# A change to a kernel

A Trainium2 kernel in Tile for eight cores. Each change is traced through the code before it is run; then its result is given, and at the end why.

## The inputs

From the reference program:

~~~python
kernel_name = 'mk_conv_preact_d2_conv_nchw256_d268d0'
~~~

The reference program's inputs, by name, type and shape, before any split over the cores:

~~~text
x: bfloat16 [32, 256, 32, 32]
L0_conv_weight: bfloat16 [256, 256, 3, 3]
L0_conv_bias: bfloat16 [256]
L1_conv_w1: bfloat16 [64, 256]
L1_conv_bn_gamma: bfloat16 [64]
L1_conv_bn_beta: bfloat16 [64]
L1_conv_bn_mean: bfloat16 [64]
L1_conv_bn_var: bfloat16 [64]
L1_conv_w2: bfloat16 [784, 64]
L1_conv_b2: bfloat16 [784]
~~~

## The kernel

This version passes the check below.

~~~python
import numpy as np
import concourse.bass as bass
from concourse import mybir
from concourse import replica_groups as RG
from concourse.dve_ops import TENSOR_ADD_SAT
from concourse.libnrt import PhysicalAddress
BF = mybir.dt.bfloat16
F16 = mybir.dt.float16
F32 = mybir.dt.float32
AF = mybir.ActivationFunctionType
ALU = mybir.AluOpType
NI = 4
HW = 1024
RB, CB = 11, 4
NW = RB * CB
PS = 24
Q = 126
FMAX = 65504.0
def input_shard_spec():
    return {"x": (("core_a", "core_b", "hbm"), None, None, None)}
def weave(*streams):
    steps = [(p, n, g) for n, (g, ps) in enumerate(st for st in streams if st) for p in ps]
    for _, _, g in sorted(steps, key=lambda e: (e[0], e[1])):
        next(g, None)
def kernel(tc, ins, outs):
    nc = tc.nc
    out = outs[0]
    x = ins["x"]
    gmat = np.zeros((128, 128), np.float32)
    for c in range(128):
        gmat[c, (c // 8) * 8:(c // 8) * 8 + 8] = 1.0 / 8.0
    par = (np.arange(128) // 16) % 2
    const = np.concatenate([gmat, (par == 0)[:, None], (par == 1)[:, None], np.eye(128)], axis=1).astype(np.float32)
    const_d = nc.inline_tensor(const)
    with tc.tile_pool(name="land", bufs=1, space=bass.MemoryType.DRAM) as dpool, \
            tc.sbuf_pool(name="persist", bufs=1) as pp, \
            tc.sbuf_pool(name="work", bufs=2) as wk, \
            tc.psum_pool(name="ps_cv", bufs=2) as ps_cv, \
            tc.psum_pool(name="ps_gen", bufs=4) as ps_gen, \
            tc.psum_pool(name="ps_c", bufs=1) as ps_c:
        land = [dpool.tile([8, 256, HW], BF, name=f"land{i}") for i in range(NI)]
        xt = [pp.tile([128, 2, HW], BF, name=f"x{i}") for i in range(NI)]
        with tc.collective(replica_groups=[list(range(8))], shared_outs=[l[:] for l in land], sems=2 * NI + 2) as cc:
            def xload(i):
                nc.scalar.dma_start(out=xt[i][:], in_=x[i].rearrange("(h c) y w -> c h (y w)", h=2))
            cst = pp.tile([128, 258], F32, name="cst")
            wpool_cm = tc.sbuf_pool(name="wload", bufs=1)
            wpool = wpool_cm.__enter__()
            wraw = [wpool.tile([128, 2304], BF, name=f"wraw{i}") for i in range(2)]
            wq = [wpool.tile([128, 2304], F16, name=f"wq{i}") for i in range(2)]
            wv = ins["L0_conv_weight"]
            for h in range(2):
                nc.sync.dma_start(out=xt[0][:, h, :], in_=x[0, 128 * h:128 * h + 128].rearrange("c y w -> c (y w)"))
            nc.scalar.dma_start(out=cst[:], in_=const_d[:])
            for oh in range(2):
                nc.sync.dma_start(out=wraw[oh][:], in_=wv[oh * 128:(oh + 1) * 128].rearrange("o c i j -> o (c i j)"))
            w1raw = pp.tile([128, 256], BF, name="w1raw")
            w2raw = pp.tile([98, 8, 128], BF, name="w2raw")
            b2raw = pp.tile([16, 49], BF, name="b2raw")
            cbb = pp.tile([128, 2], BF, name="cbb")
            bnb = pp.tile([128, 4], BF, name="bnb")
            ae = [pp.tile([128, 2, 34, 2, 17], F16, name=f"ae{i}") for i in range(2)]
            V = [pp.tile([128, 2, 4, 34, 16], F16, name=f"V{i}") for i in range(2)]
            zpad = [pp.tile([128, 2, CB, 39, 14], BF, name=f"zpad{i}") for i in range(2)]
            yt = [pp.tile([128, CB, 33, 8], BF, name=f"yt{i}") for i in range(2)]
            wp = pp.tile([128, 16, 168], BF, name="wp")
            bp = pp.tile([16, 168], BF, name="bp")
            xw = [pp.tile([128, 3, 4, CB, 128], BF, name=f"xw{k}") for k in range(2)]
            with nc.allow_non_contiguous_dma(reason="small parameter loads"):
                nc.sync.dma_start(out=cbb[:], in_=ins["L0_conv_bias"].rearrange("(h c) -> c h", h=2))
                for d in range(2):
                    nc.sync.dma_start(out=w2raw[:, :, 64 * d:64 * d + 64],
                                      in_=ins["L1_conv_w2"].rearrange("(t r) o -> r t o", r=98))
                    nc.sync.dma_start(out=w1raw[64 * d:64 * d + 64, :], in_=ins["L1_conv_w1"][:, :])
                for d in range(2):
                    for n, nm in enumerate(("bn_gamma", "bn_beta", "bn_mean", "bn_var")):
                        nc.sync.dma_start(out=bnb[64 * d:64 * d + 64, n:n + 1],
                                          in_=ins["L1_conv_" + nm].rearrange("(c o) -> c o", o=1))
                nc.sync.dma_start(out=b2raw[:], in_=ins["L1_conv_b2"].rearrange("(g k) -> g k", g=16))
            for k in range(2):
                for r in (0, 33):
                    nc.gpsimd.memset(ae[k][:, :, r], 0.0)
                nc.gpsimd.memset(ae[k][:, :, 1:33, 1, 0:1], 0.0)
                nc.gpsimd.memset(ae[k][:, :, 1:33, 0, 0:1], 0.0)
                nc.gpsimd.memset(ae[k][:, :, 1:33, :, 16:17], 0.0)
            nc.gpsimd.memset(wp[:], 0.0)
            nc.gpsimd.memset(bp[:], 0.0)
            for k in range(2):
                for h in range(2):
                    nc.gpsimd.memset(zpad[k][:, h, :, 0:3], 0.0)
                    nc.gpsimd.memset(zpad[k][:, h, :, 35:39], 0.0)
                    nc.gpsimd.memset(zpad[k][:, h, 0, 3:35, 0:3], 0.0)
                    nc.gpsimd.memset(zpad[k][:, h, 3, 3:35, 11:14], 0.0)
                nc.gpsimd.memset(yt[k][:, :, 32, :], 0.0)
                nc.gpsimd.memset(xw[k][64:128, 1, 3], 0.0)
            gm = cst[:, 0:128]
            m0, m1 = cst[:, 128:129], cst[:, 129:130]
            idf = cst[:, 130:258]
            warmw = pp.tile([128, 512], BF, name="warmw")
            nc.vector.memset(warmw[:], 0.0)
            eps = pp.tile([128, 2], F32, name="eps")
            nc.vector.memset(eps[:, 0:1], 1e-5)
            nc.vector.memset(eps[:, 1:2], 0.25e-5)
            warm = pp.tile([128, 1], F32, name="warm")
            nc.scalar.activation(warm[:], eps[:, 0:1], AF.Sqrt)
            ident = pp.tile([128, 128], BF, name="ident")
            nc.vector.tensor_copy(ident[:], idf)
            idq = {}
            for v in (0.5, 0.25, -0.25):
                idq[v] = pp.tile([128, 128], F16, name=f"idq{len(idq)}")
                nc.vector.tensor_scalar(idq[v][:], idf, v, None, ALU.mult)
            cbias = pp.tile([128, 2], F32, name="cbias")
            def stats(src, tag, var_scale, eps_col, sc):
                st = wk.tile([128, 2, 2, 6], F32, name="st" + tag)
                mv = wk.tile([128, 2, 2], F32, name="mv" + tag)
                for h in range(2):
                    for k in range(2):
                        nc.vector.bn_stats(st[:, h, k, :], src[:, h, 512 * k:512 * k + 512])
                    yield
                for h in range(2):
                    nc.vector.bn_aggr(mv[:, h, :], st[:, h, :, :])
                sq = wk.tile([128, 2], F32, name="sq" + tag)
                nc.vector.tensor_tensor(sq[:], mv[:, :, 0], mv[:, :, 0], ALU.mult)
                nc.vector.tensor_tensor(mv[:, :, 1], mv[:, :, 1], sq[:], ALU.add)
                yield
                ps = ps_gen.tile([128, 512], F32, name="gen")
                nc.tensor.matmul(ps[:, 0:4], gm, mv[:].rearrange("p h s -> p (h s)"), start=True, stop=True)
                yield
                gv = wk.tile([128, 2, 2], F32, name="gv" + tag)
                nc.vector.tensor_copy(gv[:].rearrange("p h s -> p (h s)"), ps[:, 0:4])
                nc.vector.tensor_tensor(sq[:], gv[:, :, 0], gv[:, :, 0], ALU.mult)
                nc.vector.tensor_tensor(sq[:], gv[:, :, 1], sq[:], ALU.subtract)
                nc.vector.tensor_scalar(sq[:], sq[:], 0.0, None, ALU.max)
                nc.scalar.activation(sq[:], sq[:], AF.Sqrt, bias=eps[:, eps_col:eps_col + 1], scale=var_scale)
                yield
                nc.vector.reciprocal(sc[:, :, 0], sq[:])
                nc.vector.scalar_tensor_tensor(sc[:, :, 1], gv[:, :, 0], -1.0, sc[:, :, 0], ALU.mult, ALU.mult)
                yield
            U = [pp.tile([128, 24, 128], F16, name=f"U{oh}") for oh in range(2)]
            TAPS = (((0, 0.5),), ((0, 0.25), (1, 0.25), (2, 0.25)), ((0, 0.25), (1, -0.25), (2, 0.25)), ((2, 0.5),))
            combos = [(k, ch, i) for k in range(4) for ch in range(2) for i in range(3)]
            def clip_steps(oh):
                for q in range(2):
                    sl = slice(1152 * q, 1152 * q + 1152)
                    nc.vector.tensor_scalar(wq[oh][:, sl], wraw[oh][:, sl], FMAX, -FMAX, ALU.min, ALU.max)
            def prep_conv_w(oh):
                wvw = wq[oh][:].rearrange("o (c t) -> o c t", t=9)
                for n0 in range(0, 24, 4):
                    ps = ps_gen.tile([128, 4, 128], F32, name="gen")
                    for u in range(4):
                        k, ch, i = combos[n0 + u]
                        for m, (j, v) in enumerate(TAPS[k]):
                            nc.tensor.matmul(ps[:, u, :], wvw[:, ch * 128:ch * 128 + 128, 3 * i + j], idq[v][:],
                                             start=(m == 0), stop=(m == len(TAPS[k]) - 1))
                    if (n0 // 4) % 2:
                        nc.vector.tensor_copy(U[oh][:, n0:n0 + 4, :], ps[:])
                    else:
                        nc.scalar.copy(U[oh][:, n0:n0 + 4, :], ps[:])
                    yield
            w1T = pp.tile([128, 2, 128], BF, name="w1T")
            bnsc = pp.tile([128, 2], F32, name="bnsc")
            ab = pp.tile([Q, 16, PS], BF, name="ab")
            def prep_involution():
                ps = ps_gen.tile([128, 4, 256], BF, name="gen")
                for h in range(2):
                    nc.tensor.transpose(ps[:, 0, h * 128:h * 128 + 128], w1raw[:, h * 128:h * 128 + 128], ident[:])
                nc.vector.tensor_copy(w1T[:].rearrange("p h o -> p (h o)"), ps[:, 0, :])
                yield
                ps = ps_gen.tile([128, 1024], BF, name="gen")
                for t in range(8):
                    nc.tensor.transpose(ps[:, 98 * t:98 * t + 98], w2raw[:, t, :], ident[0:98, 0:98])
                nc.vector.tensor_copy(wp[:].rearrange("p g (a b) -> p g a b", b=14)[:, :, 2:9, 7:14],
                                      ps[:, 0:784].rearrange("p (g i j) -> p g i j", g=16, i=7))
                nc.vector.tensor_copy(bp[:].rearrange("p (a b) -> p a b", b=14)[:, 2:9, 7:14],
                                      b2raw[:].rearrange("g (i j) -> g i j", i=7))
                yield
                ps = ps_gen.tile([128, 512], F32, name="gen")
                for r in range(3):
                    for s in range(8):
                        off = 14 * (2 - r) + 7 - s
                        nc.tensor.matmul(ps[0:Q, (r * 8 + s) * 16:(r * 8 + s) * 16 + 16],
                                         bp[:, off:off + Q], ident[0:16, 0:16], start=True, stop=True)
                nc.vector.tensor_copy(ab[:].rearrange("p g s -> p s g"), ps[0:Q, 0:384].rearrange("p (s g) -> p s g", g=16))
                bnf = pp.tile([128, 4], F32, name="bnf")
                nc.vector.tensor_copy(bnf[:], bnb[:])
                sd = pp.tile([128, 2], F32, name="sd")
                nc.scalar.activation(sd[:, 0:1], bnf[:, 3:4], AF.Sqrt, bias=eps[:, 0:1])
                nc.vector.reciprocal(sd[:, 1:2], sd[:, 0:1])
                nc.vector.tensor_tensor(bnsc[:, 0:1], bnf[:, 0:1], sd[:, 1:2], ALU.mult)
                nc.vector.tensor_tensor(sd[:, 0:1], bnf[:, 2:3], bnsc[:, 0:1], ALU.mult)
                nc.vector.tensor_tensor(bnsc[:, 1:2], bnf[:, 1:2], sd[:, 0:1], ALU.subtract)
                yield
            xbs = {}
            def pre_steps(i):
                X = xt[i]
                e = ae[i % 2]
                sc = wk.tile([128, 2, 2], F32, name="sca")
                yield from stats(X, "a", 0.25, 1, sc)
                for h in range(2):
                    xr = X[:, h, :].rearrange("p (y w e) -> p y w e", y=32, e=2)
                    for par_ in range(2):
                        o = e[:, h, 1:33, 1 - par_, par_:par_ + 16]
                        nc.scalar.activation(o, xr[:, :, :, par_], AF.Identity, bias=sc[:, h, 1:2], scale=sc[:, h, 0:1])
                yield
                E0, E1 = e[:, :, :, 0, 0:16], e[:, :, :, 0, 1:17]
                O0, O1 = e[:, :, :, 1, 0:16], e[:, :, :, 1, 1:17]
                for k, (a, b, op) in enumerate(((E0, E1, ALU.subtract), (O0, E1, ALU.add), (E1, O0, ALU.subtract), (O1, O0, ALU.subtract))):
                    eng = nc.vector if k < (3 if i == 0 else 2) else nc.gpsimd
                    eng.tensor_tensor(V[i % 2][:, :, k], a, b, op)
                yield
                xb = wk.tile([128, 2, HW], F32, name="xb")
                xbs[i] = xb
                for h in range(2):
                    nc.scalar.activation(xb[:, h, :], X[:, h, :], AF.Identity, bias=cbias[:, h:h + 1])
                yield
            def w16(a):
                return a.rearrange("p (a b) -> p a b", a=16)
            def conv_steps(i, oh):
                X = xt[i]
                v = V[i % 2]
                def finish(rh, bank, c1, t):
                    u = wk.tile([128, 256], F32, name="u")
                    q = wk.tile([128, 16, 16, 2], F16, name="q")
                    nc.vector.custom_op(TENSOR_ADD_SAT, out=q[:, :, :, 0], in0=w16(t[:]), in1=w16(bank[1][:, 0, :]), s0=FMAX, s1=-FMAX)
                    nc.vector.tensor_tensor(u[:], c1[:], bank[1][:, 0, :], ALU.subtract)
                    nc.vector.custom_op(TENSOR_ADD_SAT, out=q[:, :, :, 1], in0=w16(u[:]), in1=w16(bank[1][:, 1, :]), s0=FMAX, s1=-FMAX)
                    sl = slice(512 * rh, 512 * rh + 512)
                    nc.gpsimd.tensor_tensor(X[:, oh, sl], q[:].rearrange("p a b c -> p (a b c)"), xbs[i][:, oh, sl], ALU.add)
                todo = None
                for rh in range(2):
                    bank = [ps_cv.tile([128, 2, 256], F32, name="cv") for _ in range(2)]
                    for b in range(2):
                        for k in (2 * b, 2 * b + 1):
                            for n in range(6):
                                ch, ti = divmod(n, 3)
                                nc.tensor.matmul(bank[b][:, k % 2, :], U[oh][:, 6 * k + n, :],
                                                 v[:, ch, k, 16 * rh + ti:16 * rh + ti + 16, :],
                                                 start=(n == 0), stop=(n == 5))
                        if b == 0:
                            if todo:
                                finish(*todo)
                        else:
                            c1 = wk.tile([128, 256], F32, name="c1")
                            t = wk.tile([128, 256], F32, name="t")
                            nc.scalar.copy(c1[:], bank[0][:, 1, :])
                            nc.vector.tensor_tensor(t[:], bank[0][:, 0, :], c1[:], ALU.add)
                            todo = (rh, bank, c1, t)
                        yield
                finish(*todo)
                yield
            def mid_steps(i):
                X = xt[i]
                zp = zpad[i % 2]
                y = yt[i % 2]
                sc = wk.tile([128, 2, 2], F32, name="scb")
                yield from stats(X, "b", 1.0, 0, sc)
                for hh in range(2):
                    xr = X[:, hh, :].rearrange("p (y w) -> p y w", y=32)
                    for cb in range(CB):
                        lo, hi = max(0, 8 * cb - 3), min(32, 8 * cb + 11)
                        o = zp[:, hh, cb, 3:35, lo - 8 * cb + 3:hi - 8 * cb + 3]
                        eng = nc.gpsimd if (hh == 1 and i > 0) else nc.vector
                        eng.tensor_scalar(o, xr[:, :, lo:hi], sc[:, hh, 0:1], sc[:, hh, 1:2], ALU.mult, ALU.add)
                yield
                for rh in range(2):
                    ps = ps_gen.tile([128, 512], F32, name="gen")
                    for hh in range(2):
                        nc.tensor.matmul(ps[:], w1T[:, hh, :], zp[:, hh, :, 3 + 16 * rh:19 + 16 * rh, 3:11],
                                         start=(hh == 0), stop=(hh == 1))
                    nc.scalar.activation(y[:, :, 16 * rh:16 * rh + 16, :], ps[:].rearrange("p (c y w) -> p c y w", c=CB, y=16),
                                         AF.Relu, bias=bnsc[:, 1:2], scale=bnsc[:, 0:1])
                    yield
            def win_steps(i, h, xwt):
                zp = zpad[i % 2]
                for bp2 in range(2):
                    px = ps_gen.tile([128, 2, CB, 128], BF, name="gen")
                    for u in range(2):
                        blk = 2 * bp2 + u
                        for cb in range(CB):
                            nc.tensor.transpose(px[0:Q, u, cb, :], zp[:, h, cb, 9 * blk:9 * blk + 9, :].rearrange("p a b -> p (a b)"), ident[:])
                    yield
                    nc.vector.tensor_copy(xwt[0:Q, 0, 2 * bp2:2 * bp2 + 2], px[0:Q])
                    if bp2 == 0:
                        yield
                nc.sync.dma_start(out=xwt[0:84, 1, 0:4], in_=xwt[42:126, 0, 0:4])
                nc.sync.dma_start(out=xwt[84:126, 1, 0:3], in_=xwt[0:42, 0, 1:4])
                nc.sync.dma_start(out=xwt[0:42, 2, 0:3], in_=xwt[84:126, 0, 0:3])
                nc.sync.dma_start(out=xwt[42:126, 2, 0:3], in_=xwt[0:84, 0, 1:4])
                yield
            def gen_steps(i, h, A, split):
                y = yt[i % 2]
                yv = y[:].rearrange("o cb (rb r) s -> o r s rb cb", r=3)
                Af = A[:].rearrange("q g s w -> q (g s) w")
                chunks = [(k, min(11, 192 - k)) for k in range(0, 192, 11)]
                for c0 in range(0, len(chunks), 4):
                    quad = chunks[c0:c0 + 4]
                    tiles = [ps_gen.tile([128, 11, NW], F32, name="gen") for _ in quad]
                    for p0 in range(0, len(quad), 2):
                        for j in range(11):
                            for u in range(2):
                                k0, n = quad[p0 + u]
                                if j >= n:
                                    continue
                                g, s = divmod(k0 + j, PS)
                                r, s = divmod(s, 8)
                                lo = 64 * u
                                off = 14 * (2 - r) + 7 - s
                                nc.tensor.matmul(tiles[p0 + u][:, j, :], wp[lo:lo + 64, 8 * h + g, off:off + 128],
                                                 yv[lo:lo + 64, r, s, :, :], start=True, stop=True)
                    for u, (k0, n) in enumerate(quad):
                        if split and u in (1, 3) and c0 in (0, 8, 12):
                            nc.vector.tensor_copy(Af[:, k0:k0 + n, :], tiles[u][0:Q, 0:n, :])
                        else:
                            nc.scalar.copy(Af[:, k0:k0 + n, :], tiles[u][0:Q, 0:n, :])
                    yield
            def con_steps(i, h, A, xwt):
                X = xt[i]
                for r0 in range(0, RB, 4):
                    rbs = range(r0, min(r0 + 4, RB))
                    pc = ps_c.tile([128, 2, 2, 8, 32], F32, name="pc")
                    for rb in rbs:
                        b, rr = divmod(rb - r0, 2)
                        for cb in range(CB):
                            w = rb * CB + cb
                            ops = [(pc[32 * t:32 * t + 32, b, :, 3 * rr:3 * rr + 3, 8 * cb:8 * cb + 8],
                                    xwt[0:Q, rb % 3, rb // 3, cb, 32 * t:32 * t + 32]) for t in range(4)]
                            for t, (o, l) in enumerate(ops):
                                nc.tensor.matmul(o, l, ab[:, 8 * h + 2 * t:8 * h + 2 * t + 2, :], start=True, stop=False,
                                                 tile_position=(0, 32 * t))
                            for t, (o, l) in enumerate(ops):
                                nc.tensor.matmul(o, l, A[:, 2 * t:2 * t + 2, :, w], start=False, stop=True,
                                                 tile_position=(0, 32 * t))
                    yield
                    tt = wk.tile([128, 2, 192], F32, name="tt")
                    pv = [pc[:, :, g2, 0:6, :].rearrange("p b r c -> p b (r c)") for g2 in range(2)]
                    if r0 + 4 <= RB:
                        pieces = [(slice(0, 2), 192, 96 * r0)]
                    else:
                        pieces = [(slice(0, 1), 192, 96 * r0), (slice(1, 2), 64, 96 * r0 + 192)]
                    for bs, n, px0 in pieces:
                        nb = bs.stop - bs.start
                        xs = X[:, h, px0:px0 + nb * n].rearrange("p (b n) -> p b n", b=nb)
                        nc.vector.scalar_tensor_tensor(tt[:, bs, 0:n], pv[0][:, bs, 0:n], m0, xs, ALU.mult, ALU.add)
                        nc.vector.scalar_tensor_tensor(xs, pv[1][:, bs, 0:n], m1, tt[:, bs, 0:n], ALU.mult, ALU.add)
                    yield
            ov = out.rearrange("(r i) c y w -> i r c (y w)", i=NI)
            def exchange(sends, collects):
                def cut(t, piece):
                    _, c0, cn, p0, pn, _ = piece
                    return t[c0:c0 + cn, p0:p0 + pn]
                def mine(piece):
                    i, c0, cn, p0, pn, _ = piece
                    if cn == 256:
                        return xt[i][:, :, p0:p0 + pn]
                    return xt[i][:, c0 // 128, p0:p0 + pn]
                def split(t, piece):
                    return t.rearrange("(h p) x -> p h x", h=2) if piece[2] == 256 else t
                for arm in tc.SwitchCoreId([mybir.EngineType.Pool], n=128):
                    r = arm.logical % 8
                    base = arm.logical - r
                    phys = [RG.logical_to_physical_core_id(base + c, 0) for c in range(8)]
                    pa = PhysicalAddress.from_phys(phys[0], node_id=0)
                    if r != 0:
                        mask = RG.get_dma_mask_from_physical(arm.pa.phys, phys[0])
                        for pc in sends:
                            cc.remote_dma(split(cut(land[pc[0]][r], pc), pc), mine(pc), remote_sem=cc.sems[pc[5]],
                                          pid=pa.pnc, routing_id=pa.rid, dma_engine_mask=mask)
                    else:
                        cc.wait_entry_barrier(synchronizes=[l[:] for l in land])
                        tot = sum(bin(RG.get_dma_mask_from_physical(phys[c], phys[0])).count("1") for c in range(1, 8))
                        for pc in sends:
                            nc.gpsimd.dma_start(split(cut(ov[pc[0], 0], pc), pc), mine(pc))
                        for pc in collects:
                            i, c0, cn, p0, pn, sm = pc
                            cc.wait_inc(cc.sems[sm], tot, acquire=[land[i][:, c0:c0 + cn, p0:p0 + pn]])
                            nc.gpsimd.dma_start(ov[i, 1:8, c0:c0 + cn, p0:p0 + pn], land[i][1:8, c0:c0 + cn, p0:p0 + pn])
            pieces = [(n // 2, 128 * (n % 2), 128, 0, HW, n) for n in range(2 * NI - 1)]
            last = [(NI - 1, 128, 128, 384 * k, min(384, HW - 384 * k), 2 * NI - 1 + k) for k in range(3)]
            def move(n):
                exchange([pieces[n]], [pieces[n - 1]] if n else [])
                yield
            apool_box = []
            def drain(g):
                for _ in g:
                    pass
            def warm_pe(n):
                ps = ps_gen.tile([128, 512], F32, name="gen")
                for _ in range(n):
                    nc.tensor.matmul(ps[:], warmw[:, 0:128], warmw[:], start=True, stop=True)
            def body():
                warm_pe(9)
                pre0 = pre_steps(0)
                next(pre0)
                next(pre0)
                clip_steps(0)
                next(pre0)
                next(pre0)
                next(pre0)
                next(pre0)
                next(pre0)
                weave((prep_conv_w(0), (1, 2, 3, 4, 5, 6)), (pre0, (3.5,)))
                xload(1)
                clip_steps(1)
                nc.vector.tensor_copy(cbias[:], cbb[:])
                next(pre0)
                pre1 = pre_steps(1)
                weave((conv_steps(0, 0), (0, 2, 4, 6, 8)), (prep_conv_w(1), (1, 1.5, 3, 3.5, 5, 5.5)),
                      (pre1, (4.2, 5.2, 6.1, 6.2, 7.8, 7.9)))
                xload(2)
                wpool_cm.__exit__(None, None, None)
                apool_box.append(tc.sbuf_pool(name="abuf", bufs=3, reuse_waits="tile"))
                apool = apool_box[0].__enter__()
                weave((conv_steps(0, 1), (0, 2, 4, 6, 8)), (pre1, (1.2, 3.2, 5.2)), (prep_involution(), (2.4, 4.4, 6.4)))
                xload(3)
                weave((conv_steps(1, 0), (0, 2, 4, 6, 8)), (mid_steps(0), (1.1, 1.2, 2.1, 2.2, 4.2, 4.3, 4.9, 8.2, 8.3)))
                prev = None
                for s in range(2 * NI):
                    i, h = divmod(s, 2)
                    A = apool.tile([Q, 8, PS, NW], BF, name="A")
                    unit = s + 3
                    cv = conv_steps(*divmod(unit, 2)) if unit < 2 * NI else None
                    pre = pre_steps(unit // 2 + 1) if (unit % 2 == 1 and unit // 2 + 1 < NI) else None
                    mid = mid_steps(i + 1) if (h == 1 and i + 1 < NI) else None
                    weave((gen_steps(i, h, A, s >= 5), (0, 2, 4, 6, 8)),
                          cv and (cv, (0.5, 2.5, 4.5, 6.5, 8.5)),
                          prev and (con_steps(*prev), (0.8, 1.5, 2.8, 3.5, 4.8, 5.5)),
                          (win_steps(i, h, xw[h]), (0.7, 1.6, 2.6, 3.2)),
                          pre and (pre, (0.2, 1.2, 1.4, 2.55, 3.3, 3.9, 4.2, 5.2, 7)),
                          mid and (mid, (0.2, 1.2, 1.4, 2.55, 3.3, 3.9, 4.2, 7.1, 7.2)),
                          s and (move(s - 1), (6,)))
                    prev = (i, h, A, xw[h])
                con = con_steps(*prev)
                for k in range(3):
                    next(con)
                    next(con)
                    exchange([last[k]], [last[k - 1]] if k else pieces[-1:])
                exchange([], [last[-1]])
            with tc.manual_schedule():
                body()
            apool_box[0].__exit__(None, None, None)
~~~

## The check

Each version is built for the chip and then run in the instruction-level simulator with its race detector on. The run must end, and the outputs must be finite and agree with the reference within bounds. A version can fail by a data race, a semaphore race, a deadlock, NaN or inf, wrong values, a read of memory that it has not written, or a refusal by the build. The simulator fills memory that was never written with NaN and refuses most reads of bytes that still belong to an earlier tile. Tile gives a tile its slot at its first write; tiles of one tag take their slots in the order in which the code first writes them, while other ready work may be reordered; a deadlock over slots is found when the kernel is built.

## Change 1, to the kernel above

~~~diff
--- before.py
+++ after.py
@@ -201,7 +201,7 @@
                     for par_ in range(2):
                         o = e[:, h, 1:33, 1 - par_, par_:par_ + 16]
                         nc.scalar.activation(o, xr[:, :, :, par_], AF.Identity, bias=sc[:, h, 1:2], scale=sc[:, h, 0:1])
-                yield
+                        yield
                 E0, E1 = e[:, :, :, 0, 0:16], e[:, :, :, 0, 1:17]
                 O0, O1 = e[:, :, :, 1, 0:16], e[:, :, :, 1, 1:17]
                 for k, (a, b, op) in enumerate(((E0, E1, ALU.subtract), (O0, E1, ALU.add), (E1, O0, ALU.subtract), (O1, O0, ALU.subtract))):
@@ -211,8 +211,8 @@
                 xb = wk.tile([128, 2, HW], F32, name="xb")
                 xbs[i] = xb
                 for h in range(2):
-                    nc.scalar.activation(xb[:, h, :], X[:, h, :], AF.Identity, bias=cbias[:, h:h + 1])
-                yield
+                    nc.gpsimd.tensor_scalar(xb[:, h, :], X[:, h, :], cbias[:, h:h + 1], None, ALU.add)
+                    yield
             def w16(a):
                 return a.rearrange("p (a b) -> p a b", a=16)
             def conv_steps(i, oh):
@@ -398,19 +398,18 @@
                 next(pre0)
                 next(pre0)
                 next(pre0)
-                weave((prep_conv_w(0), (1, 2, 3, 4, 5, 6)), (pre0, (3.5,)))
+                weave((prep_conv_w(0), (1, 2, 3, 4, 5, 6)), (pre0, (1.5, 2.5, 3.5, 4.5, 4.6)))
                 xload(1)
                 clip_steps(1)
                 nc.vector.tensor_copy(cbias[:], cbb[:])
-                next(pre0)
                 pre1 = pre_steps(1)
                 weave((conv_steps(0, 0), (0, 2, 4, 6, 8)), (prep_conv_w(1), (1, 1.5, 3, 3.5, 5, 5.5)),
-                      (pre1, (4.2, 5.2, 6.1, 6.2, 7.8, 7.9)))
+                      (pre0, (1.1, 1.2)), (pre1, (4.2, 5.2, 6.1, 6.2, 7.8, 7.9)))
                 xload(2)
                 wpool_cm.__exit__(None, None, None)
                 apool_box.append(tc.sbuf_pool(name="abuf", bufs=3, reuse_waits="tile"))
                 apool = apool_box[0].__enter__()
-                weave((conv_steps(0, 1), (0, 2, 4, 6, 8)), (pre1, (1.2, 3.2, 5.2)), (prep_involution(), (2.4, 4.4, 6.4)))
+                weave((conv_steps(0, 1), (0, 2, 4, 6, 8)), (pre1, (1.2, 2.2, 3.2, 4.2, 5.2, 5.4, 5.6)), (prep_involution(), (2.4, 4.4, 6.4)))
                 xload(3)
                 weave((conv_steps(1, 0), (0, 2, 4, 6, 8)), (mid_steps(0), (1.1, 1.2, 2.1, 2.2, 4.2, 4.3, 4.9, 8.2, 8.3)))
                 prev = None
@@ -425,7 +424,7 @@
                           cv and (cv, (0.5, 2.5, 4.5, 6.5, 8.5)),
                           prev and (con_steps(*prev), (0.8, 1.5, 2.8, 3.5, 4.8, 5.5)),
                           (win_steps(i, h, xw[h]), (0.7, 1.6, 2.6, 3.2)),
-                          pre and (pre, (0.2, 1.2, 1.4, 2.55, 3.3, 3.9, 4.2, 5.2, 7)),
+                          pre and (pre, (0.2, 1.2, 1.4, 2.55, 3.3, 3.9, 4.2, 4.55, 6.2, 6.3, 6.55, 6.6, 6.7)),
                           mid and (mid, (0.2, 1.2, 1.4, 2.55, 3.3, 3.9, 4.2, 7.1, 7.2)),
                           s and (move(s - 1), (6,)))
                     prev = (i, h, A, xw[h])
@@ -435,6 +434,6 @@
                     next(con)
                     exchange([last[k]], [last[k - 1]] if k else pieces[-1:])
                 exchange([], [last[-1]])
-            with tc.manual_schedule():
+            with tc.manual_schedule(engines={mybir.EngineType.PE,mybir.EngineType.Pool,mybir.EngineType.SP}):
                 body()
             apool_box[0].__exit__(None, None, None)
~~~

### Trace

1. The diff, hunk by hunk.
   - `pre_steps`, first hunk: the `yield` moves inside `for par_`, so the four ACT activations into `ae[i % 2]` end in four yields instead of one.
   - `pre_steps`, second hunk: the `xb` fill goes from `nc.scalar.activation` to `nc.gpsimd.tensor_scalar` with pointer scalar `cbias[:, h:h + 1]`, and its `yield` moves inside `for h`. Tiles touched: `xb` (tag xb, `wk`, 2 slots), `xt[i]`, `cbias`.
   - `body`: the first weave gives `pre0` five positions instead of one; the lone `next(pre0)` after the `cbias` copy goes; the second weave gains `(pre0, (1.1, 1.2))`; the weave of `conv_steps(0, 1)` gives `pre1` seven positions instead of three.
   - The steady loop: `pre` gets 13 positions instead of 9.
   - `tc.manual_schedule()` gains `engines={PE, Pool, SP}`; no buffer changes.

2. Yields of `pre_steps`. In `stats`, the `yield` after the inner `for k` gives Y1 and Y2 (h=0, 1); after `mv[:, :, 1] + sq` comes Y3; after the `gm` matmul Y4; after the Sqrt Y5; after `sc[:, :, 1]` Y6. In the old form the activations end at Y7, the four `V` ops at Y8 and `xb` at Y9. In the new form the activations end at Y7, Y8, Y9 and Y10, the `V` ops at Y11, `xb[:, 0, :]` at Y12 and `xb[:, 1, :]` at Y13. The total is 13.

3. Do the steady positions match 13? The tuple `(0.2, 1.2, 1.4, 2.55, 3.3, 3.9, 4.2, 4.55, 6.2, 6.3, 6.55, 6.6, 6.7)` has 13 entries: six for `stats`, 4.2, 4.55, 6.2 and 6.3 for the activations, 6.55 for `V`, 6.6 and 6.7 for `xb`. This matches.

4. Does `pre1` match? The second weave gives it six positions, (4.2, 5.2, 6.1, 6.2, 7.8, 7.9), which are Y1 to Y6. The third gives seven, (1.2, 2.2, 3.2, 4.2, 5.2, 5.4, 5.6): Y7 to Y10, then Y11 at 5.2, Y12 at 5.4, Y13 at 5.6. Six plus seven is 13, so image 1 has its `V[1]` and `xbs[1]` before `conv_steps(1, 0)`.

5. Does `pre0` match? Before the first weave `body` calls `next(pre0)` twice, then `clip_steps(0)`, then `next(pre0)` five times: seven calls, unchanged. Old: seven calls end at Y7 (all activations), the weave at 3.5 runs Y8, and the single call after `nc.vector.tensor_copy(cbias[:], cbb[:])` runs Y9, the `xb` fill. New: seven calls end at Y7, which is now only the activation for h=0, par_=0. The five weave positions then run:
   - 1.5: Y8, activation h=0, par_=1.
   - 2.5: Y9, activation h=1, par_=0.
   - 3.5: Y10, activation h=1, par_=1.
   - 4.5: Y11, the four `V[0]` ops.
   - 4.6: Y12, `xb = wk.tile(...)`, `xbs[0] = xb`, and `nc.gpsimd.tensor_scalar(xb[:, 0, :], X[:, 0, :], cbias[:, 0:1], None, ALU.add)`.

   The next weave runs Y13 at 1.1, and 1.2 exhausts the generator; `next(g, None)` absorbs that. Seven plus five plus two is 14 for 13 yields, one more than the other images use.

6. Who writes `cbias` before the call at 4.6? The name is created by `cbias = pp.tile([128, 2], F32, name="cbias")`. Its only write is `nc.vector.tensor_copy(cbias[:], cbb[:])` in `body`, which stands after `weave((prep_conv_w(0), ...), (pre0, (1.5, 2.5, 3.5, 4.5, 4.6)))`, after `xload(1)` and after `clip_steps(1)`. The DMA earlier in `kernel` fills `cbb`, a BF tile, not `cbias`. No memset touches it. `weave` sorts by position and executes every entry, so the entry at 4.6 is traced before the weave returns.

7. Could the free scheduling of DVE pull the copy ahead of the read? Dependencies follow the traced order: the Pool read of `cbias[:, 0:1]` is traced first, the DVE write second, so the edge between them is a write after a read. It holds the write back until the read has finished, if it acts at all. There is no earlier write from which a read-after-write edge could come. With Pool among the engines named in `manual_schedule`, nothing visible moves the read later either. The read meets 128 partitions of 4 bytes that nothing has written; the tile has not even had its first write, which is when it gets a slot. The fault does not depend on timing.

8. What would follow in numbers? NaN from `cbias` would pass through the add into `xb[:, 0, :]` and by `finish` into `X[:, 0, :]` of image 0. The unwritten read itself comes before any such spread.

9. Is the half at Y13 sound? It is traced at 1.1 in the second weave, after the copy of `cbias`, and the first `finish` of `conv_steps(0, 0)` is at position 4. That one reads `xbs[0][:, 0, ...]` and writes X half 0. Half 1 of `X` is overwritten only by `conv_steps(0, 1)` in the following weave. This half closes.

10. Is the new operand legal for Pool? `xt[i]` and `xb` are SBUF tiles from `sbuf_pool`, and `cbias` is SBUF, so the Trainium skill's PSUM rule that GpSimd cannot touch PSUM is not met. The pointer scalar is fp32, and `mid_steps` has Pool `tensor_scalar` with `sc` pointers of the same dtype. The operation runs lane by lane on equal partitions, so the skill's warning that consecutive Pool instructions do not order different Q7 cores concerns no byte crossing partitions here.

11. Slots of `xb`: with two buffers, image 2's fill at s=0 takes image 0's slot. Image 0's last readers are the `finish` calls of `conv_steps(0, 1)`, traced two weaves before on Pool itself. Image 3's fill at s=2 takes image 1's slot; `conv_steps(1, 1)`, unit 3, ended at s=0. Neither wait points at later work.

12. Buffers `ae` and `V`: image 2 writes `ae[0]` from 4.2 and `V[0]` at 6.55 of s=0, after both convolutions of image 0, and `conv_steps(2, 0)` is unit 4 at s=1. The order holds.

13. The `engines=` argument leaves ACT and DVE out of the manual order. The code of `manual_schedule` is not printed, so the acceptance of the argument and the resulting order on ACT and DVE cannot be settled; no finding rests on it.

14. Weighing. Every changed place but one closes. The exception is a count: the five `pre0` positions in the first weave reach Y12, and `xb[:, 0, :]` for image 0 consumes `cbias[:, 0:1]` before its sole producer has been traced. It is certain on every schedule and comes early. It should be met as a read of unwritten memory, ahead of any NaN in an output; a builder complaint about a tile read without a write would be the same fault seen sooner.

Verdict before the run: it reads memory that it has not written, or goes out of bounds (chance of passing: 3 in 100).

### Result

The version read memory that it had not written, or went out of bounds.

~~~text
concourse.bass_interp.WorkerFailure: Worker process crashed during simulation: 1 (exit code 1), 2 (exit code 1), 3 (exit code 1), 4 (exit code 1), 5 (exit code 1), 6 (exit code 1), 7 (exit code 1), 8 (exit code 1)
Worker 1 raised RuntimeError: Attempt to read data for sbuf tensor cbias_214 (id: 39) accessed memory that's uninitialized
(The other workers' errors are in this exception's `raised`, and on stderr.)
~~~

## Trying a fix

Steps 5 and 6 found it: worker 1's uninitialized `cbias_214` is the pointer scalar of `xb[:, 0, :]` at position 4.6. The repair must trace the `cbias` copy before that weave; moving the one line there keeps all the new positions.

~~~diff
--- before.py
+++ after.py
@@ -399,8 +399,8 @@
                 next(pre0)
                 next(pre0)
+                nc.vector.tensor_copy(cbias[:], cbb[:])
                 weave((prep_conv_w(0), (1, 2, 3, 4, 5, 6)), (pre0, (1.5, 2.5, 3.5, 4.5, 4.6)))
                 xload(1)
                 clip_steps(1)
-                nc.vector.tensor_copy(cbias[:], cbb[:])
                 pre1 = pre_steps(1)
                 weave((conv_steps(0, 0), (0, 2, 4, 6, 8)), (prep_conv_w(1), (1, 1.5, 3, 3.5, 5, 5.5)),
~~~

The copy now precedes both Pool reads of `cbias` in traced order, so each read waits for it. Its own source `cbb` is filled by a DMA traced much earlier, and no tile or slot is added. What remains open is the partly manual schedule: ACT and DVE may be ordered freely, and a slot deadlock or a refusal of `engines=` could have been hidden. The message came from simulation, so the build had accepted the version, which makes both unlikely. Chance of passing: 88 in 100.

The patched version passed the check.

The pass confirms that the early copy gives both `xb[:, h, :]` fills of image 0 a written `cbias`; it tests no hunk alone, and the patched version was not run on a chip. The patch cures the fault and keeps all the new positions. It gives up only the copy's later place in traced order. "The repair must trace the `cbias` copy before that weave" is too strong: moving `pre0`'s position 4.6 behind the copy would also do.

## Why change 1 failed

Tile takes dependencies from traced order, so outside a run-time loop a write traced after a read only waits behind it and can never supply it. That reading before any write fails comes from the check. In the original kernel the single `next(pre0)` after the copy protected the fill.

On a chip (not run), the add would take whatever those bytes held as the bias for image 0's first channel half, by the code's own order.

The trace in hindsight. Steps 5 and 6 decided it, and step 7 rightly saw that the only edge would be a write after a read. The word "only" in step 9 is too wide, since `con_steps(0, 1)` also writes half 1 of image 0's `X`; it does so later, at s=2, so the conclusion of that step stands. The count of 14 calls for 13 yields in step 5 recounts correctly; the patched version keeps it, and the extra call is harmless.

Step 13 left `engines=` open, since `manual_schedule` is not printed, so "Every changed place but one closes" in step 14 claimed too much before the run; the patched version keeps that argument and passes, so it was accepted and its order held in the simulator. The pass likewise bears out, for the simulator, steps 10 to 12 on the Pool operand, the `xb` slots and the `ae` and `V` reuse. No second fault showed.

To carry over. When yields are added to a generator whose steps are spread over several weaves, recount which yield each position reaches, and check that every tile read there, such as a bias written by a plain line between two weaves, has been written earlier in traced order.
